# A change to a kernel

A Trainium2 kernel in raw Bass. Each change is traced through the code before it is run; then its result is given, and at the end why.

## The inputs

From the reference program:

~~~python
kernel_name = 'mk_seq_preln_d1_jaxref_r4_f75eec'
_drawn_inputs = setup_inputs
def setup_inputs(seed: int=0):
    np.random.seed(seed)
    _w = jnp.asarray
    def _L0_attn_setup():
        import jax, jax.numpy as jnp
        import numpy as np
        D_IN = 256
        D_OUT = 256
        key = jax.random.key(seed)
        kx, kq, kk, kv = jax.random.split(key, 4)
        x = jax.random.normal(kx, (4, 512, D_IN), dtype=jnp.float32)
        s = 1.0 / np.sqrt(D_IN)
        Wq = jax.random.uniform(kq, (D_IN, D_OUT), jnp.float32, -s, s)
        Wk = jax.random.uniform(kk, (D_IN, D_OUT), jnp.float32, -s, s)
        Wv = jax.random.uniform(kv, (D_IN, D_OUT), jnp.float32, -s, s)
        return {'x': x, 'Wq': Wq, 'Wk': Wk, 'Wv': Wv}
    _L0_attn_in = _L0_attn_setup()
    def _L0_ffn_setup():
        import jax, jax.numpy as jnp
        import numpy as np
        B, S, H = (2, 512, 256)
        E_ROUTED = 8
        TOP_K = 2
        I = 512
        key = jax.random.key(seed)
        ks = jax.random.split(key, 9)
        s = 0.02
        return {'x': jax.random.normal(ks[0], (B, S, H), dtype=jnp.float32), 'shared_gate': jax.random.normal(ks[1], (I, H), dtype=jnp.float32) * s, 'shared_up': jax.random.normal(ks[2], (I, H), dtype=jnp.float32) * s, 'shared_down': jax.random.normal(ks[3], (H, I), dtype=jnp.float32) * s, 'gate_w': jax.random.normal(ks[4], (E_ROUTED, H, I), dtype=jnp.float32) * s, 'up_w': jax.random.normal(ks[5], (E_ROUTED, H, I), dtype=jnp.float32) * s, 'down_w': jax.random.normal(ks[6], (E_ROUTED, I, H), dtype=jnp.float32) * s, 'router_w': jax.random.normal(ks[7], (E_ROUTED, H), dtype=jnp.float32) * s, 'routing_bias': jnp.zeros((E_ROUTED,), dtype=jnp.float32)}
    _L0_ffn_in = _L0_ffn_setup()
    _d = {'L0_attn_x': _L0_attn_in['x'], 'L0_attn_Wq': _L0_attn_in['Wq'], 'L0_attn_Wk': _L0_attn_in['Wk'], 'L0_attn_Wv': _L0_attn_in['Wv'], 'L0_ffn_shared_gate': _L0_ffn_in['shared_gate'], 'L0_ffn_shared_up': _L0_ffn_in['shared_up'], 'L0_ffn_shared_down': _L0_ffn_in['shared_down'], 'L0_ffn_gate_w': _L0_ffn_in['gate_w'], 'L0_ffn_up_w': _L0_ffn_in['up_w'], 'L0_ffn_down_w': _L0_ffn_in['down_w'], 'L0_ffn_router_w': _L0_ffn_in['router_w'], 'L0_ffn_routing_bias': _L0_ffn_in['routing_bias']}
    _x0 = _d['L0_attn_x']
    _d['L0_attn_x'] = jax.random.normal(jax.random.fold_in(jax.random.key(seed), 1), (8, 512, 256), dtype=_x0.dtype)
    del _x0
    return _d
def setup_inputs(seed=0):
    import zlib
    import numpy as np
    out = dict(_drawn_inputs(seed))
    spreads = {'L0_ffn_routing_bias': (0.0, 0.8)}
    factors = {'L0_ffn_gate_w': 3.398,
     'L0_ffn_up_w': 3.355,
     'L0_ffn_down_w': 3.355,
     'L0_ffn_router_w': 3.923,
     'L0_ffn_shared_gate': 2.858,
     'L0_ffn_shared_up': 2.692,
     'L0_ffn_shared_down': 2.703}
    for name, (base, spread) in spreads.items():
        noise = np.random.default_rng([zlib.crc32(name.encode()), seed]).standard_normal(out[name].shape)
        drawn = base * np.exp(spread * noise) if base else spread * noise
        out[name] = jnp.asarray(drawn.astype(out[name].dtype))
    for name, factor in factors.items():
        out[name] = (out[name] * factor).astype(out[name].dtype)
    return out
~~~

## The kernel

This version passes the check below. Parts that the changes do not touch are left out, as marked.

~~~python
from contextlib import ExitStack
import concourse.bass as bass
from concourse import mybir
F32 = mybir.dt.float32
F16 = mybir.dt.float16
BF16 = mybir.dt.bfloat16
I32 = mybir.dt.int32
ALU = mybir.AluOpType
ACT = mybir.ActivationFunctionType
X = mybir.AxisListType.X
ds = bass.ds
P = 128
B, S, D = 8, 512, 256
T = B * S
E, TOPK, I = 8, 2, 512
NB = S // P
KD = D // P
KI = I // P
NP = NB * (NB + 1) // 2
TT = 256
BLOCKS = (TOPK * T - E) // P + E
PAIRS = (TOPK * T // P - E) // 2
SINGLES = BLOCKS - 2 * PAIRS
TILES = PAIRS + (SINGLES + 1) // 2
TAB = PAIRS + SINGLES
EPS = 1e-5
WS = 16.0
NEG = -1e30
FAR = float(1 << 20)
MAT = KD * I
WJ = 3 * MAT
CH = WJ // 4
CHUNKS = 4
REG = T + P
SPARE = E * REG
ROWS = (E + 1) * REG
RW = 2 * D + 2 * (1 + E)
RC = RW // 2
SHARED = T // TT
assert PAIRS % 2 == 0 and TILES % 2 == 0 and SINGLES % 2 == 1
def wait(eng, sem, value):
    if isinstance(value, int) and value <= 0:
        return
    eng.wait_ge(sem, value)
def gate(eng, sem, value, passed):
    if isinstance(value, int) and value <= 0:
        return
    eng.wait_ge(sem, value)
    eng.sem_inc(passed, 1)
class Chain:
    def __init__(self, eng, sem, per, run):
        self.eng, self.sem, self.per, self.run, self.k = eng, sem, per, run, 0
    def then(self, ins):
        ins.then_inc(self.sem, 1)
        self.k += 1
        assert self.k <= self.per
        return ins
    def last(self):
        self.eng.wait_ge(self.sem, self.run * self.per + self.k)
def build(nc, x, wq_t, wk_t, wv, w_all, router, bias, out):
    with ExitStack() as ctx:
        ctx.enter_context(nc.allow_low_precision(reason="sums of whole numbers below 2^24, written as int32"))
        def sb(name, width, dt):
            return ctx.enter_context(nc.sbuf_tensor(name, [P, width], dt))
        def sem(name):
            return ctx.enter_context(nc.semaphore(name))
        rows = nc.dram_tensor("rows", [ROWS, RC], I32, kind="Internal").ap()
# ... lines 68 to 73 left out
        xn32 = sb("xn32", NB * D, F32)
# ... lines 75 to 83 left out
        th = sb("th", 2 * 2 * TT, F32)
# ... lines 85 to 122 left out
        aux = sb("aux", 2 * 2 * (1 + E), I32)
        start_tab = sb("start_tab", TAB + 2, I32)
        w_tab = sb("w_tab", TAB + 2, I32)
        ti = sb("ti", 2 * E, I32)
        tneg = sb("tneg", TAB, F32)
        xt = xn2t
        ysb = p32
        tabs = phl[:, :].bitcast(F32)
        tio, oh, ot = (tabs[:, i * PAIRS * E:(i + 1) * PAIRS * E] for i in range(3))
        tf = tabs[:, 3 * PAIRS * E:3 * PAIRS * E + 10 * E]
        tsum = tabs[:, 3 * PAIRS * E + 10 * E:3 * PAIRS * E + 10 * E + 2 * PAIRS]
        bank = [ctx.enter_context(nc.psum_tensor(f"bank{i}", [P, 512], F32)) for i in range(8)]
        G, U, Y = [bank[0], bank[2]], [bank[1], bank[3]], bank[4]
        PT0, PT1, PT2 = bank[5], bank[6], bank[7]
        T_BANK, V_BANK, S_BANK, PV_BANK = (PT0, PT1), (PT2, U[1]), (G[1], PT0, PT1, PT2), (PT1, PT2)
        PX_BANK = PT0
# ... lines 139 to 180 left out
        gu_mm = sem("gu_mm")
        f_tanh, f_sg, f_h, f_hi, f_lo = sem("f_tanh"), sem("f_sg"), sem("f_h"), sem("f_hi"), sem("f_lo")
        dn_mm = sem("dn_mm")
        y_read = sem("y_read")
        xt_in = [sem("xt_in0"), sem("xt_in1")]
        ax_in = [sem("ax_in0"), sem("ax_in1")]
        y_out = sem("y_out")
        out_done = sem("out_done")
        sp_past, pool_past, dve_past, act_past = (sem(f"{n}_past") for n in ("sp", "pool", "dve", "act"))
        R_STEPS = 13
        LN1_STEPS, LN2_STEPS = 7, 6
        T_STEPS, T2_STEPS = 19, 16
        ZERO_ROWS, ROWS_PER = 16, TOPK * NB * 16
        R_MASK = 7
        AX_LAST = 8 * PAIRS + 16 * (TILES - 2 - PAIRS)
        AW = 2 * (1 + E)
        def at(q):
            return q * (q + 1) // 2
        P32_AT, PHL_AT = (0, P, 4 * P, 0), (0, 8 * P, 2 * P, 8 * P)
        def blk(t3):
            return t3.rearrange("p (n d) -> p n d", n=NB)
        def w_ap(j, part, off, n):
            return w[:, ds(j * (2 * WJ) + (part * WJ + off), n)]
        PASSES = ((0, 0), (0, 1), (1, 0))
        block = ctx.enter_context(nc.Block())
        @block.sync
        def _(sp):
# ... lines 208 to 218 left out
            def w_load(chunk, slot):
                gate(sp, w_lo, chunk - 1, sp_past)
                sp.dma_start(wst[:, slot * CH:(slot + 1) * CH],
                             w_all[:, ds(chunk * CH, CH)]).then_inc(w_in[slot], 16)
            w_load(0, 0)
            w_load(1, 1)
            def x_load(b, done):
                sp.dma_start(blk(x1[:, b * NB * D:(b + 1) * NB * D]),
                             x[b * S:(b + 1) * S, :].rearrange("(n p) d -> p n d", p=P)).then_inc(done, 16)
            x_load(1, x_second)
            def xn_transpose(b):
                gate(sp, s_mm, NB * b, sp_past)
                gate(sp, xn_lo, b + 1, sp_past)
                sp.dma_start_transpose(xnt[:, :].rearrange("p (n r) -> p n r", r=P),
                                       xnrow[:, :]).then_inc(xnt_in, 16)
# ... lines 234 to 238 left out
            def out_base(b):
                gate(sp, y_read, 2 * b + 2, sp_past)
                sp.dma_start(out[ds(b * S, S), :].rearrange("(n p) d -> p n d", p=P),
                             blk(x1[:, ds(b * (NB * D), NB * D)])).then_inc(out_done, 16)
# ... lines 243 to 288 left out
            def free_rows(read):
                gate(sp, gu_mm, read, sp_past)
            def free_aux(used):
                gate(sp, y_out, used, sp_past)
            def load_tile(n, slot, read, used):
                row = sp.value_load(start_tab[0:1, ds(n, 1)], min_val=0, max_val=ROWS - TT)
                free_rows(read)
                sp.dma_start_transpose(
                    xt[:, slot * 4 * TT:(slot + 1) * 4 * TT].rearrange("p (c r) -> p c r", r=TT),
                    rows[ds(row, TT), 0:D].bitcast(F16)).then_inc(xt_in[slot], 16)
                free_aux(used)
                sp.dma_start(aux[:, slot * AW:(slot + 1) * AW].rearrange("p (a c) -> p a c", a=2),
                             rows[ds(row, TT), D:RC].rearrange("(a p) c -> p a c", p=P)
                             ).then_inc(ax_in[slot], 16)
            def load_blocks(n, slot, entry, blocks=2):
                found = [sp.value_load(start_tab[0:1, ds(entry + a, 1)], min_val=0, max_val=ROWS - P)
                         for a in range(blocks)]
                free_rows(n * 2 + (2 * SHARED - 2))
                for a, row in enumerate(found):
                    sp.dma_start_transpose(
                        xt[:, (slot * 2 + a) * 4 * P:(slot * 2 + a + 1) * 4 * P].rearrange("p (c r) -> p c r", r=P),
                        rows[ds(row, P), 0:D].bitcast(F16)).then_inc(xt_in[slot], 16)
                free_aux(n * 32 - 32)
                for a, row in enumerate(found):
                    sp.dma_start(aux[:, (slot * 2 + a) * (1 + E):(slot * 2 + a + 1) * (1 + E)],
                                 rows[ds(row, P), D:RC]).then_inc(ax_in[slot], 16)
            sp.wait_ge(tab, T_STEPS)
            sp.wait_ge(rows_in, ZERO_ROWS + B * ROWS_PER)
            load_tile(0, 0, 2 * SHARED - 4, 0)
# ... lines 318 to 320 left out
                for s in range(2):
                    load_tile(n + s, s, n * 2 + (2 * SHARED - 2 + 2 * s), n * 32 - (32 - 32 * s))
            sp.wait_ge(tab2, T2_STEPS)
            with sp.Fori(PAIRS, TILES - 2, 2) as n:
                for s in range(2):
                    load_blocks(n + s, s, n * 2 + (2 * s - PAIRS))
            load_blocks(TILES - 2, 0, TAB - 3)
            load_blocks(TILES - 1, 1, TAB - 1, blocks=1)
            sp.wait_ge(y_out, 32 * TILES - 16)
        @block.gpsimd
        def _(pool):
            cc = nc.gpsimd
            steps = [0]
            def const(ins):
                ins.then_inc(c_rdy, 1)
                steps[0] += 1
            def const_wait():
                pool.wait_ge(c_rdy, steps[0])
            const(cc.iota(tokidx[:, :], pattern=[[P, B * NB]], base=0, channel_multiplier=1))
            pool.wait_ge(c_dve, 1)
            cc.iota(xrow[0][:, 0:RW].bitcast(I32)[:, D:D + 1], pattern=[[0, 1]], base=T,
                    channel_multiplier=1).then_inc(c_pad, 1)
# ... lines 343 to 361 left out
            def rstd_of(i, lns, steps, run, rdy):
                pool.wait_ge(lns, run * steps + 6)
                cc.tensor_tensor(rstd[i][:, :], ve[i][:, :], halves[:, :], ALU.pow).then_inc(rdy, 1)
            def xn_low(b):
                pool.wait_ge(xn_hi, b + 1)
                cc.tensor_tensor(xnrow[:, :].rearrange("p (n c) -> p n c", n=NB)[:, :, D:2 * D], blk(xn32[:, :]),
                                 xnrow[:, :].rearrange("p (n c) -> p n c", n=NB)[:, :, 0:D],
                                 ALU.subtract).then_inc(xn_lo, 1)
            def w_low(g, slot, j, c):
                gate(pool, w_hi, g + 1, pool_past)
                cc.tensor_tensor(w[:, ds(j * (2 * WJ) + (WJ + c * CH), CH)], wst[:, slot * CH:(slot + 1) * CH],
                                 w[:, ds(j * (2 * WJ) + c * CH, CH)], ALU.subtract).then_inc(w_lo, 1)
            def put_idx(b, par):
                if par == 0:
                    pool.wait_ge(rows_in, ZERO_ROWS)
                cc.tensor_copy(xrow[par][:, :].bitcast(I32).rearrange("p (n c) -> p n c", n=NB)[:, :, D],
                               tokidx[:, ds(b * NB, NB)]).then_inc(idx_put, 1)
            def scatter(b, par, k):
                gate(pool, sidx_rdy, b + 1, pool_past)
                gate(pool, xrow_in, b * 16 + 16, pool_past)
                gate(pool, idx_put, b + 1, pool_past)
                for n in range(NB):
                    cc.indirect_dma_start(
                        rows, bass.IndirectOffsetOnAxis(ap=sidx[:, k * NB + n:k * NB + n + 1], axis=0),
                        xrow[par][:, n * RW:(n + 1) * RW].bitcast(I32), None).then_inc(rows_in, 16)
# ... lines 387 to 422 left out
            for q in range(NB):
                pool.wait_ge(pt_in[q], 16 * B)
            cc.iota(tio.rearrange("p (t e) -> p t e", t=PAIRS), pattern=[[1, PAIRS], [0, E]],
                    base=0, channel_multiplier=0, **imp).then_inc(tio_rdy, 1)
            put_idx(B - 1, (B - 1) % 2)
            for k in range(TOPK):
                scatter(B - 1, (B - 1) % 2, k)
            def y_add(n, slot, cnt, single=False, blocks=2):
                gate(pool, y_read, n + (SHARED + 1), pool_past)
                gate(pool, ax_in[slot], cnt, pool_past)
                for a in range(blocks):
                    if a == 0 or single:
                        gate(pool, y_out, n * 32 + 16 * a, pool_past)
                    cc.indirect_dma_start(
                        out, bass.IndirectOffsetOnAxis(
                            ap=aux[:, slot * AW + a * (1 + E):slot * AW + a * (1 + E) + 1], axis=0),
                        ysb[:, (slot * 2 + a) * D:(slot * 2 + a + 1) * D], None,
                        compute_op=ALU.add).then_inc(y_out, 16)
            pool.wait_ge(out_done, 16 * B)
            pool.wait_ge(dump_in, 16)
            y_add(0, 0, 16)
            with pool.Fori(1, PAIRS - 1, 2) as n:
                for s in range(2):
                    y_add(n + s, (1 + s) % 2, n * 8 + (8 + 16 * s))
            y_add(PAIRS - 1, 1, 8 * PAIRS)
            with pool.Fori(PAIRS, TILES - 2, 2) as n:
                for s in range(2):
                    y_add(n + s, s, n * 16 + (32 - 8 * PAIRS), single=True)
            y_add(TILES - 2, 0, AX_LAST + 32, single=True)
            y_add(TILES - 1, 1, AX_LAST + 16, blocks=1)
        @block.scalar
        def _(act):
            a = nc.scalar
            def copy(o, i, scale=1.0):
                return a.activation(o, i, ACT.Copy, scale=scale)
            def w_split(g, slot, cnt, j, c):
                piece = wst[:, slot * CH:(slot + 1) * CH]
                act.wait_ge(w_in[slot], cnt)
                copy(piece, piece, WS).then_inc(w_scaled, 1)
                gate(act, w_scaled, g + 1, act_past)
                copy(w[:, ds(j * (2 * WJ) + c * CH, CH)], piece).then_inc(w_hi, 1)
            def xn_normalise(b):
                gate(act, ln1, b * LN1_STEPS + LN1_STEPS, act_past)
# ... lines 466 to 473 left out
            def xn_high(b):
                act.wait_ge(xn_put, b + 1)
                if isinstance(b, int) and b < 2:
                    wait(act, xnt_in, 16 * b)
                else:
                    gate(act, xn2t_in, 32 * b - 32, act_past)
                    act.wait_ge(xrow_in, 16 * b - 16)
                copy(xnrow[:, :].rearrange("p (n c) -> p n c", n=NB)[:, :, 0:D], blk(xn32[:, :])).then_inc(xn_hi, 1)
# ... lines 482 to 491 left out
            def ffn_half(t, half, inline=False):
                tanh(t, half, inline)
                split_h(t, half, inline)
            def tanh(t, half, inline=False):
                act.wait_ge(gu_mm, t * 2 + half + 1)
                if not inline:
                    act.wait_ge(f_lo, t * 2 - 2 + half + 1)
                a.activation(th[:, half * 512:(half + 1) * 512], G[half][:, :], ACT.Tanh,
                             scale=0.5 / WS).then_inc(f_tanh, 1)
            def split_h(t, half, inline=False):
                act.wait_ge(f_h, t * 2 + half + 1)
                if not inline:
                    act.wait_ge(dn_mm, t * 2 - 2 + half + 1)
                copy(h[:, half * 512:(half + 1) * 512], th[:, half * 512:(half + 1) * 512]).then_inc(f_hi, 1)
            def xn2_high(b, par, h2):
                if h2 == 0:
                    act.wait_ge(xnt_in, 16 * B if isinstance(b, int) and b == B - 1 else 16 * b + 32)
                act.wait_ge(xn2_put, NB * b + 2 * h2 + 2)
                copy(xnrow[:, :].rearrange("p (n c) -> p n c", n=NB)[:, 2 * h2:2 * h2 + 2, 0:D],
                     blk(xn32[:, :])[:, 2 * h2:2 * h2 + 2]).then_inc(xn2_hi, 1)
# ... lines 512 to 580 left out
            act.wait_ge(lg_read, B)
            a.activation(ez[:, :], z[:, :], ACT.Exp, scale=-1.0).then_inc(r_exp, 1)
            for t in (SHARED - 2, SHARED - 1):
                for half in range(2):
                    ffn_half(t, half)
            def y_copy(n, slot, cnt, free, single=False, blocks=2):
                entries = [n * 2 + (a - PAIRS) for a in range(blocks)] if single else [n]
                found = [act.value_load(w_tab[0:1, ds(i, 1)], min_val=0, max_val=E) for i in entries]
                gate(act, ax_in[slot], cnt, act_past)
                gate(act, y_out, free, act_past)
                gate(act, dn_mm, n * 2 + (2 * SHARED + blocks), act_past)
                for c in range(blocks):
                    j = found[c if single else 0]
                    ins = a.activation(ysb[:, (slot * 2 + c) * D:(slot * 2 + c + 1) * D], Y[:, c * D:(c + 1) * D],
                                       ACT.Copy, scale=aux[:, :].bitcast(F32)[
                                           :, ds(j + (slot * AW + c * (1 + E)), 1)])
                ins.then_inc(y_read, 1)
            def tile(n, before=None, single=False, halves_=2):
                ffn_half(n + SHARED, 0)
                if before is not None:
                    y_copy(n - 1, *before, single=single)
                if halves_ == 2:
                    ffn_half(n + SHARED, 1)
            act.wait_ge(tab, T_STEPS)
            tile(0)
            tile(1, (0, 16, 0))
            tile(2, (1, 16, 0))
            with act.Fori(3, PAIRS - 1, 2) as n:
                for s in range(2):
                    tile(n + s, (s, n * 8 + 8, n * 32 - (64 - 32 * s)))
            for n in (PAIRS - 1, PAIRS):
                tile(n, ((n - 1) % 2, 16 * ((n - 1) // 2 + 1), 32 * (n - 2)))
            act.wait_ge(tab2, T2_STEPS)
            with act.Fori(PAIRS + 1, TILES - 1, 2) as n:
                for s in range(2):
                    tile(n + s, (s, n * 16 + (16 - 8 * PAIRS), n * 32 - (64 - 32 * s)), single=True)
            n = TILES - 1
            tile(n, (0, AX_LAST + 32, 32 * (n - 2)), single=True, halves_=1)
            y_copy(n, 1, AX_LAST + 16, 32 * (n - 1), single=True, blocks=1)
        @block.vector
        def _(dve):
            d = nc.vector
# ... lines 623 to 625 left out
            d.memset(cumh[:, :], 0.0).then_inc(c_dve, 1)
            def low(o, full, hi, scale=None):
                if scale is None:
                    return d.tensor_tensor(o, full, hi, ALU.subtract)
                return d.scalar_tensor_tensor(out=o, in0=full, scalar=scale, in1=hi, op0=ALU.mult, op1=ALU.subtract)
            def stats_of(i, lns, steps, run, src, chain=None):
                c = Chain(dve, lns, steps, run)
                for n in range(NB):
                    ins = d.bn_stats(stats[:, 6 * n:6 * n + 6], src(n))
                c.then(ins)
                aggregate(i, c)
                return c
            def aggregate(i, c):
                gate(dve, c.sem, c.run * c.per + 1, dve_past)
                for n in range(NB):
                    c.then(d.bn_aggr(mv[i][:, 2 * n:2 * n + 2], stats[:, 6 * n:6 * n + 6]))
                c.last()
                c.then(d.tensor_scalar(ve[i][:, :], mv[i][:, :].rearrange("p (n c) -> p n c", c=2)[:, :, 1],
                                       EPS, None, ALU.add))
            def shift_of(run, c):
                dve.wait_ge(rstd1_rdy, run + 1)
                c.then(d.scalar_tensor_tensor(out=nmr[:, :], in0=mv[0][:, :].rearrange("p (n c) -> p n c", c=2)[:, :, 0],
                                              scalar=-1.0, in1=rstd[0][:, :], op0=ALU.mult, op1=ALU.mult))
            def x_of(b):
                return lambda i: x1[:, ds(b * (NB * D) + i * D, D)]
# ... lines 651 to 671 left out
            def read_logits(r, o=Y):
                dve.wait_ge(lg_mm, r + 1)
                d.scalar_tensor_tensor(out=z[:, :], in0=o[:, 0:NB * E], scalar=1.0 / WS, in1=biases[:, :],
                                       op0=ALU.mult, op1=ALU.add).then_inc(lg_read, 1)
# ... lines 676 to 689 left out
            def one_hots(r, c):
                c.then(d.tensor_copy(idxf[:, :].rearrange("p (k n) -> p k n", k=TOPK),
                                     ix8[:, :].rearrange("p (n e) -> p e n", e=E)[:, 0:TOPK, :])); c.last()
                c.then(d.tensor_tensor(b3(one_hot), eidx[:, :].unsqueeze(1).to_broadcast([P, TOPK * NB, E]),
                                       idxf[:, :].unsqueeze(2).to_broadcast([P, TOPK * NB, E]), ALU.is_equal)); c.last()
                c.then(d.tensor_tensor(mask[:, :], one_hot[:, 0:NB * E], one_hot[:, NB * E:2 * NB * E], ALU.add))
                assert c.k == R_MASK
# ... lines 697 to 711 left out
            def places(r):
                dve.wait_ge(px_mm, r + 1)
                d.tensor_tensor(pos[:, :], PX_BANK[:, 0:NB * E], base[:, :], ALU.add).then_inc(px_dve, 1)
                d.tensor_copy(cumh[:, :], cum[:, :]).then_inc(px_dve, 1)
            def row_numbers(r):
# ... lines 717 to 721 left out
                dve.wait_ge(rows_in, ROWS_PER * r + ZERO_ROWS)
                d.tensor_reduce(sidx[:, :], b3(pm), X, ALU.add).then_inc(sidx_rdy, 1)
            def ffn_half(t, half):
                g, u = G[half], U[half]
                tb = th[:, half * 512:(half + 1) * 512]
                dve.wait_ge(f_tanh, t * 2 + half + 1)
                d.scalar_tensor_tensor(out=tb, in0=tb, scalar=1.0, in1=g[:, :], op0=ALU.add,
                                       op1=ALU.mult).then_inc(f_sg, 1)
                dve.wait_ge(f_sg, t * 2 + half + 1)
                d.scalar_tensor_tensor(out=tb, in0=tb, scalar=0.5 / (WS * WS), in1=u[:, :], op0=ALU.mult,
                                       op1=ALU.mult).then_inc(f_h, 1)
            def ffn_low(t, half):
                tb = th[:, half * 512:(half + 1) * 512]
                dve.wait_ge(f_hi, t * 2 + half + 1)
                low(h[:, (2 + half) * 512:(3 + half) * 512], tb, h[:, half * 512:(half + 1) * 512]).then_inc(f_lo, 1)
            def add_shared(t, blk0):
                dve.wait_ge(dn_mm, t * 2 + 2)
                o = x1[:, ds(blk0 * D, 2 * D)]
                d.scalar_tensor_tensor(out=o, in0=Y[:, :], scalar=1.0 / WS, in1=o, op0=ALU.mult,
                                       op1=ALU.add).then_inc(y_read, 1)
            def ln2_put(b, h2):
                if h2 == 0:
                    dve.wait_ge(xn_lo, b + 2 if not isinstance(b, int) or b < B - 1 else B)
                    dve.wait_ge(rstd2_rdy, b + 1)
                for i in (2 * h2, 2 * h2 + 1):
                    d.tensor_scalar(xn32[:, i * D:(i + 1) * D], x_of(b)(i), mv[1][:, 2 * i:2 * i + 1],
                                    rstd[1][:, i:i + 1], ALU.subtract, ALU.mult).then_inc(xn2_put, 1)
            def ln2_low(b, par, h2):
                dve.wait_ge(xn2_hi, 2 * b + h2 + 1)
                r0 = xnrow[:, :].rearrange("p (n c) -> p n c", n=NB)[:, 2 * h2:2 * h2 + 2]
                low(r0[:, :, D:2 * D], blk(xn32[:, :])[:, 2 * h2:2 * h2 + 2], r0[:, :, 0:D]).then_inc(xn2_lo, 1)
# ... lines 753 to 763 left out
                def p_low(q):
                    n = (q + 1) * P
                    dve.wait_ge(p_hi, NB * b + q + 1)
                    low(phl[:, PHL_AT[q] + n:PHL_AT[q] + 2 * n], p32[:, P32_AT[q]:P32_AT[q] + n],
                        phl[:, PHL_AT[q]:PHL_AT[q] + n]).then_inc(p_lo, 1)
# ... lines 769 to 810 left out
                def second_products():
                    ffn_low(tb, 0)
                    add_shared(ta, b * NB - NB)
                    ffn_low(tb, 1)
# ... lines 815 to 846 left out
            CF, INC, PREV, VAL, TMP, ONE, STEP, NBL, BASE, USED = (r_(i) for i in range(10))
            CNT = PT2[0:1, 0:E]
# ... lines 849 to 897 left out
            table_of_singles()
            def tile(n, shared_before=False):
                t = n + SHARED
                ffn_half(t, 0)
                if shared_before:
                    add_shared(SHARED - 1, T // P - 2)
                ffn_low(t, 0)
                ffn_half(t, 1)
                ffn_low(t, 1)
            tile(0, True)
            with dve.Fori(1, TILES - 1) as n:
                tile(n)
            ffn_half(SHARED + TILES - 1, 0)
            ffn_low(SHARED + TILES - 1, 0)
        @block.tensor
        def _(pe):
            mm = nc.tensor.matmul
# ... lines 915 to 924 left out
            def gate_up(t, half, j, moving, shape3, covered=False):
                if not covered:
                    pe.wait_ge(f_h, t * 2 - 2 + half + 1)
                for m, o in enumerate((G[half], U[half])):
                    for i in range(2):
                        dst = o[:, i * TT:(i + 1) * TT]
                        if shape3:
                            dst = dst.rearrange("p (n r) -> p n r", r=P)
                        cnt = 0
                        for k in range(KD):
                            for ws, ms in PASSES:
                                ins = mm(dst, w_ap(j, ws, m * MAT + k * I + (2 * half + i) * P, P),
                                         moving(ms * KD + k), start=(cnt == 0), stop=(cnt == 3 * KD - 1))
                                cnt += 1
                ins.then_inc(gu_mm, 1)
            def down(t, j, covered=False):
                if not covered:
                    pe.wait_ge(y_read, t)
                cnt = 0
                for half in range(2):
                    pe.wait_ge(f_lo, t * 2 + half + 1)
                    for i in (2 * half, 2 * half + 1):
                        for hs, ws in PASSES:
                            for a in range(2):
                                ins = mm(Y[:, a * D:(a + 1) * D],
                                         h[:, (hs * KI + i) * TT + a * P:(hs * KI + i) * TT + (a + 1) * P],
                                         w_ap(j, ws, 2 * MAT + i * D, D), start=(cnt == 0),
                                         stop=(cnt == 6 * KI - 1), skip_group_check=True)
                                cnt += 1
                    ins.then_inc(dn_mm, 1)
# ... lines 955 to 991 left out
            def half_batch(src4, i):
                return lambda c: src4[:, 2 * i:2 * i + 2, c, :]
# ... lines 994 to 1061 left out
            pe.wait_ge(px_dve, 3 * B)
            mm(PT2[:, 0:E], ones[:, :], cumh[:, :], start=True, stop=True).then_inc(cnt_mm, 1)
            gate_up(tb, 0, 0, half_batch(xn4, 1), True)
            down(ta, 0)
            gate_up(tb, 1, 0, half_batch(xn4, 1), True)
            def expert(entry):
                return pe.value_load(w_tab[0:1, ds(entry, 1)], min_val=0, max_val=E)
            def block_gate_up(t, a, j, slot):
                pe.wait_ge(f_h, t * 2 - 2 + a + 1)
                for m, o in enumerate((G[a], U[a])):
                    for i in range(KI):
                        cnt = 0
                        for k in range(KD):
                            for ws, ms in PASSES:
                                c = (slot * 2 + a) * 4 + ms * KD + k
                                ins = mm(o[:, i * P:(i + 1) * P], w_ap(j, ws, m * MAT + k * I + i * P, P),
                                         xt[:, c * P:(c + 1) * P], start=(cnt == 0), stop=(cnt == 3 * KD - 1))
                                cnt += 1
                ins.then_inc(gu_mm, 1)
            def block_down(t, js):
                pe.wait_ge(y_read, t)
                for a, j in enumerate(js):
                    pe.wait_ge(f_lo, t * 2 + a + 1)
                    cnt = 0
                    for i in range(KI):
                        for hs, ws in PASSES:
                            ins = mm(Y[:, a * D:(a + 1) * D],
                                     h[:, (2 * hs + a) * 2 * TT + i * P:(2 * hs + a) * 2 * TT + (i + 1) * P],
                                     w_ap(j, ws, 2 * MAT + i * D, D), start=(cnt == 0),
                                     stop=(cnt == 3 * KI - 1))
                            cnt += 1
                    ins.then_inc(dn_mm, 1)
            def tile(n, slot, cnt, j, j_before):
                t = n + SHARED
                moving = lambda c: xt[:, (slot * 4 + c) * TT:(slot * 4 + c + 1) * TT]
                pe.wait_ge(xt_in[slot], cnt)
                gate_up(t, 0, j, moving, False)
                down(t - 1, expert(n - 1) if j_before is None else j_before)
                gate_up(t, 1, j, moving, False)
            def block_tile(n, slot, cnt, blocks=2, after_pair=False):
                t = n + SHARED
                entry = n * 2 - PAIRS
                pe.wait_ge(xt_in[slot], cnt)
                block_gate_up(t, 0, expert(entry), slot)
                if after_pair:
                    down(t - 1, expert(PAIRS - 1))
                else:
                    block_down(t - 1, [expert(entry - 2), expert(entry - 1)])
                if blocks == 2:
                    block_gate_up(t, 1, expert(entry + 1), slot)
            pe.wait_ge(tab, T_STEPS)
            pe.wait_ge(w_lo, (E + 1) * CHUNKS)
            tile(0, 0, 16, expert(0), 0)
# ... lines 1115 to 1118 left out
                tile(n + 1, 0, n * 8 + 24, j_next, j)
            tile(PAIRS - 1, 1, 8 * PAIRS, expert(PAIRS - 1), None)
            pe.wait_ge(tab2, T2_STEPS)
            block_tile(PAIRS, 0, 8 * PAIRS + 32, after_pair=True)
            with pe.Fori(PAIRS + 1, TILES - 1, 2) as n:
                block_tile(n, 1, n * 16 + (16 - 8 * PAIRS))
                block_tile(n + 1, 0, n * 16 + (48 - 8 * PAIRS))
            block_tile(TILES - 1, 1, AX_LAST + 16, blocks=1)
            block_down(SHARED + TILES - 1, [expert(TAB - 1)])
def kernel(**inputs):
    import numpy as np
    import concourse.bacc as bacc
    from concourse.bass_utils import run_bass_kernel_spmd
    g = lambda n: np.asarray(inputs[n])
    nc = bacc.Bacc("TRN2", target_bir_lowering=False, num_devices=1)
    def up(a):
        return a.reshape(KD, P, I).transpose(1, 0, 2).reshape(P, KD * I)
    def down(a):
        return a.reshape(KI, P, D).transpose(1, 0, 2).reshape(P, KI * D)
    cols = [up(g("L0_ffn_shared_gate").T), up(g("L0_ffn_shared_up").T), down(g("L0_ffn_shared_down").T)]
    for e in range(E):
        cols += [up(g("L0_ffn_gate_w")[e]), up(g("L0_ffn_up_w")[e]), down(g("L0_ffn_down_w")[e])]
    arrays = {
        "x": np.ascontiguousarray(g("L0_attn_x").reshape(T, D)),
        "wq_t": np.ascontiguousarray(g("L0_attn_Wq").T),
        "wk_t": np.ascontiguousarray(g("L0_attn_Wk").T),
        "wv": np.ascontiguousarray(g("L0_attn_Wv")),
        "w_all": np.ascontiguousarray(np.concatenate(cols, axis=1)),
        "router": np.ascontiguousarray(g("L0_ffn_router_w").T),
        "bias": np.ascontiguousarray(g("L0_ffn_routing_bias")),
    }
    aps = {n: nc.dram_tensor(n, a.shape, F32, kind="ExternalInput").ap() for n, a in arrays.items()}
    out = nc.dram_tensor("out", (T + P, D), F32, kind="ExternalOutput").ap()
    build(nc, **aps, out=out)
    r = run_bass_kernel_spmd(nc, [arrays], core_ids=[0])
    return r.results[0]["out"][:T].reshape(B, S, D)
~~~

## The check

Each version is built for the chip and then run in the instruction-level simulator with its race detector on. The run must end, and the outputs must be finite and agree with the reference within bounds. A version can fail by a data race, a semaphore race, a deadlock, NaN or inf, wrong values, a read of memory that it has not written, or a refusal by the build. The simulator fills memory that was never written with NaN and refuses most reads of bytes that still belong to an earlier tile.

## Change 1, to the kernel above

~~~diff
--- before.py
+++ after.py
@@ -21,7 +21,6 @@
 BLOCKS = (TOPK * T - E) // P + E
 PAIRS = (TOPK * T // P - E) // 2
 SINGLES = BLOCKS - 2 * PAIRS
-TILES = PAIRS + (SINGLES + 1) // 2
 TAB = PAIRS + SINGLES
 EPS = 1e-5
 WS = 16.0
@@ -37,7 +36,8 @@
 RW = 2 * D + 2 * (1 + E)
 RC = RW // 2
 SHARED = T // TT
-assert PAIRS % 2 == 0 and TILES % 2 == 0 and SINGLES % 2 == 1
+FFN0 = SHARED + PAIRS
+assert PAIRS % 2 == 0 and SINGLES % 2 == 1
 def wait(eng, sem, value):
     if isinstance(value, int) and value <= 0:
         return
@@ -126,12 +126,15 @@
         ti = sb("ti", 2 * E, I32)
         tneg = sb("tneg", TAB, F32)
         xt = xn2t
+        aux_b = xn32
+        ht = v
         ysb = p32
         tabs = phl[:, :].bitcast(F32)
         tio, oh, ot = (tabs[:, i * PAIRS * E:(i + 1) * PAIRS * E] for i in range(3))
         tf = tabs[:, 3 * PAIRS * E:3 * PAIRS * E + 10 * E]
         tsum = tabs[:, 3 * PAIRS * E + 10 * E:3 * PAIRS * E + 10 * E + 2 * PAIRS]
         bank = [ctx.enter_context(nc.psum_tensor(f"bank{i}", [P, 512], F32)) for i in range(8)]
+        YB = (bank[4], bank[5])
         G, U, Y = [bank[0], bank[2]], [bank[1], bank[3]], bank[4]
         PT0, PT1, PT2 = bank[5], bank[6], bank[7]
         T_BANK, V_BANK, S_BANK, PV_BANK = (PT0, PT1), (PT2, U[1]), (G[1], PT0, PT1, PT2), (PT1, PT2)
@@ -184,6 +187,8 @@
         y_read = sem("y_read")
         xt_in = [sem("xt_in0"), sem("xt_in1")]
         ax_in = [sem("ax_in0"), sem("ax_in1")]
+        aux_b_in, now_put = sem("aux_b_in"), sem("now_put")
+        ht_in = [sem("ht_in0"), sem("ht_in1")]
         y_out = sem("y_out")
         out_done = sem("out_done")
         sp_past, pool_past, dve_past, act_past = (sem(f"{n}_past") for n in ("sp", "pool", "dve", "act"))
@@ -192,7 +197,6 @@
         T_STEPS, T2_STEPS = 19, 16
         ZERO_ROWS, ROWS_PER = 16, TOPK * NB * 16
         R_MASK = 7
-        AX_LAST = 8 * PAIRS + 16 * (TILES - 2 - PAIRS)
         AW = 2 * (1 + E)
         def at(q):
             return q * (q + 1) // 2
@@ -300,18 +304,23 @@
                 sp.dma_start(aux[:, slot * AW:(slot + 1) * AW].rearrange("p (a c) -> p a c", a=2),
                              rows[ds(row, TT), D:RC].rearrange("(a p) c -> p a c", p=P)
                              ).then_inc(ax_in[slot], 16)
-            def load_blocks(n, slot, entry, blocks=2):
-                found = [sp.value_load(start_tab[0:1, ds(entry + a, 1)], min_val=0, max_val=ROWS - P)
-                         for a in range(blocks)]
-                free_rows(n * 2 + (2 * SHARED - 2))
-                for a, row in enumerate(found):
-                    sp.dma_start_transpose(
-                        xt[:, (slot * 2 + a) * 4 * P:(slot * 2 + a + 1) * 4 * P].rearrange("p (c r) -> p c r", r=P),
-                        rows[ds(row, P), 0:D].bitcast(F16)).then_inc(xt_in[slot], 16)
-                free_aux(n * 32 - 32)
-                for a, row in enumerate(found):
-                    sp.dma_start(aux[:, (slot * 2 + a) * (1 + E):(slot * 2 + a + 1) * (1 + E)],
-                                 rows[ds(row, P), D:RC]).then_inc(ax_in[slot], 16)
+            def load_block(b, slot):
+                row = sp.value_load(start_tab[0:1, ds(b + PAIRS, 1)], min_val=0, max_val=ROWS - P)
+                free_rows(b + (2 * FFN0 - 1))
+                sp.dma_start_transpose(
+                    xt[:, slot * 4 * TT:slot * 4 * TT + 4 * P].rearrange("p (c r) -> p c r", r=P),
+                    rows[ds(row, P), 0:D].bitcast(F16)).then_inc(xt_in[slot], 16)
+            def load_aux(b):
+                row = sp.value_load(start_tab[0:1, ds(b + PAIRS, 1)], min_val=0, max_val=ROWS - P)
+                sp.dma_start(aux_b[:, ds(b * (1 + E), 1 + E)],
+                             rows[ds(row, P), D:RC].bitcast(F32)).then_inc(aux_b_in, 16)
+            def h_transpose(b, slot):
+                if not isinstance(b, int) or b > 1:
+                    gate(sp, dn_mm, b + (2 * FFN0 - 1), sp_past)
+                gate(sp, f_lo, b + (2 * FFN0 + 1), sp_past)
+                sp.dma_start_transpose(
+                    ht[:, slot * 8 * P:(slot + 1) * 8 * P].rearrange("p (c r) -> p c r", r=P),
+                    h[:, slot * 4 * TT:(slot + 1) * 4 * TT]).then_inc(ht_in[slot], 16)
             sp.wait_ge(tab, T_STEPS)
             sp.wait_ge(rows_in, ZERO_ROWS + B * ROWS_PER)
             load_tile(0, 0, 2 * SHARED - 4, 0)
@@ -321,12 +330,21 @@
                 for s in range(2):
                     load_tile(n + s, s, n * 2 + (2 * SHARED - 2 + 2 * s), n * 32 - (32 - 32 * s))
             sp.wait_ge(tab2, T2_STEPS)
-            with sp.Fori(PAIRS, TILES - 2, 2) as n:
+            load_block(0, 0)
+            load_block(1, 1)
+            with sp.Fori(0, SINGLES) as b:
+                load_aux(b)
+            for b in range(2):
+                load_block(b + 2, b)
+                h_transpose(b, b)
+            with sp.Fori(2, SINGLES - 3, 2) as b:
                 for s in range(2):
-                    load_blocks(n + s, s, n * 2 + (2 * s - PAIRS))
-            load_blocks(TILES - 2, 0, TAB - 3)
-            load_blocks(TILES - 1, 1, TAB - 1, blocks=1)
-            sp.wait_ge(y_out, 32 * TILES - 16)
+                    load_block(b + (2 + s), s)
+                    h_transpose(b + s, s)
+            load_block(SINGLES - 1, 0)
+            for b in range(SINGLES - 3, SINGLES):
+                h_transpose(b, b % 2)
+            sp.wait_ge(y_out, 32 * PAIRS + 16 * SINGLES)
         @block.gpsimd
         def _(pool):
             cc = nc.gpsimd
@@ -427,17 +445,25 @@
             put_idx(B - 1, (B - 1) % 2)
             for k in range(TOPK):
                 scatter(B - 1, (B - 1) % 2, k)
-            def y_add(n, slot, cnt, single=False, blocks=2):
+            def y_add(n, slot, cnt):
                 gate(pool, y_read, n + (SHARED + 1), pool_past)
                 gate(pool, ax_in[slot], cnt, pool_past)
-                for a in range(blocks):
-                    if a == 0 or single:
-                        gate(pool, y_out, n * 32 + 16 * a, pool_past)
+                gate(pool, y_out, n * 32, pool_past)
+                for a in range(2):
                     cc.indirect_dma_start(
                         out, bass.IndirectOffsetOnAxis(
                             ap=aux[:, slot * AW + a * (1 + E):slot * AW + a * (1 + E) + 1], axis=0),
                         ysb[:, (slot * 2 + a) * D:(slot * 2 + a + 1) * D], None,
                         compute_op=ALU.add).then_inc(y_out, 16)
+            def y_add_block(b, slot):
+                now = aux[:, slot * AW:slot * AW + 1]
+                cc.tensor_copy(now, aux_b[:, :].bitcast(I32)[:, ds(b * (1 + E), 1)]).then_inc(now_put, 1)
+                gate(pool, now_put, b + 1, pool_past)
+                gate(pool, y_read, b + (FFN0 + 1), pool_past)
+                gate(pool, y_out, b * 16 + 32 * PAIRS, pool_past)
+                cc.indirect_dma_start(
+                    out, bass.IndirectOffsetOnAxis(ap=now, axis=0),
+                    ysb[:, slot * 2 * D:(slot * 2 + 1) * D], None, compute_op=ALU.add).then_inc(y_out, 16)
             pool.wait_ge(out_done, 16 * B)
             pool.wait_ge(dump_in, 16)
             y_add(0, 0, 16)
@@ -445,11 +471,11 @@
                 for s in range(2):
                     y_add(n + s, (1 + s) % 2, n * 8 + (8 + 16 * s))
             y_add(PAIRS - 1, 1, 8 * PAIRS)
-            with pool.Fori(PAIRS, TILES - 2, 2) as n:
+            pool.wait_ge(aux_b_in, 16 * SINGLES)
+            with pool.Fori(0, SINGLES - 1, 2) as b:
                 for s in range(2):
-                    y_add(n + s, s, n * 16 + (32 - 8 * PAIRS), single=True)
-            y_add(TILES - 2, 0, AX_LAST + 32, single=True)
-            y_add(TILES - 1, 1, AX_LAST + 16, blocks=1)
+                    y_add_block(b + s, s)
+            y_add_block(SINGLES - 1, 0)
         @block.scalar
         def _(act):
             a = nc.scalar
@@ -583,24 +609,41 @@
             for t in (SHARED - 2, SHARED - 1):
                 for half in range(2):
                     ffn_half(t, half)
-            def y_copy(n, slot, cnt, free, single=False, blocks=2):
-                entries = [n * 2 + (a - PAIRS) for a in range(blocks)] if single else [n]
-                found = [act.value_load(w_tab[0:1, ds(i, 1)], min_val=0, max_val=E) for i in entries]
+            def y_copy(n, slot, cnt, free):
+                j = act.value_load(w_tab[0:1, ds(n, 1)], min_val=0, max_val=E)
                 gate(act, ax_in[slot], cnt, act_past)
                 gate(act, y_out, free, act_past)
-                gate(act, dn_mm, n * 2 + (2 * SHARED + blocks), act_past)
-                for c in range(blocks):
-                    j = found[c if single else 0]
+                gate(act, dn_mm, n * 2 + (2 * SHARED + 2), act_past)
+                for c in range(2):
                     ins = a.activation(ysb[:, (slot * 2 + c) * D:(slot * 2 + c + 1) * D], Y[:, c * D:(c + 1) * D],
                                        ACT.Copy, scale=aux[:, :].bitcast(F32)[
                                            :, ds(j + (slot * AW + c * (1 + E)), 1)])
                 ins.then_inc(y_read, 1)
-            def tile(n, before=None, single=False, halves_=2):
+            def tile(n, before=None):
                 ffn_half(n + SHARED, 0)
                 if before is not None:
-                    y_copy(n - 1, *before, single=single)
-                if halves_ == 2:
-                    ffn_half(n + SHARED, 1)
+                    y_copy(n - 1, *before)
+                ffn_half(n + SHARED, 1)
+            def block_h(b, slot):
+                act.wait_ge(gu_mm, b + (2 * FFN0 + 1))
+                act.wait_ge(f_lo, b + (2 * FFN0 - 1))
+                a.activation(th[:, slot * 512:(slot + 1) * 512], G[slot][:, :], ACT.Tanh,
+                             scale=0.5 / WS).then_inc(f_tanh, 1)
+                act.wait_ge(f_h, b + (2 * FFN0 + 1))
+                if isinstance(b, int) and b < 2:
+                    act.wait_ge(dn_mm, 2 * FFN0)
+                else:
+                    act.wait_ge(ht_in[slot], b * 8 - 8 * slot)
+                copy(h[:, slot * 1024:slot * 1024 + 512], th[:, slot * 512:(slot + 1) * 512]).then_inc(f_hi, 1)
+            def y_copy_block(b, slot):
+                j = act.value_load(w_tab[0:1, ds(b + PAIRS, 1)], min_val=0, max_val=E)
+                if isinstance(b, int) and b == 0:
+                    gate(act, y_out, 32 * (PAIRS - 1), act_past)
+                else:
+                    gate(act, y_out, b * 16 + (32 * PAIRS - 16), act_past)
+                gate(act, dn_mm, b + (2 * FFN0 + 1), act_past)
+                a.activation(ysb[:, slot * 2 * D:(slot * 2 + 1) * D], YB[slot][:, 0:D], ACT.Copy,
+                             scale=aux_b[:, ds(j + b * (1 + E), 1)]).then_inc(y_read, 1)
             act.wait_ge(tab, T_STEPS)
             tile(0)
             tile(1, (0, 16, 0))
@@ -608,15 +651,21 @@
             with act.Fori(3, PAIRS - 1, 2) as n:
                 for s in range(2):
                     tile(n + s, (s, n * 8 + 8, n * 32 - (64 - 32 * s)))
-            for n in (PAIRS - 1, PAIRS):
-                tile(n, ((n - 1) % 2, 16 * ((n - 1) // 2 + 1), 32 * (n - 2)))
+            n = PAIRS - 1
+            tile(n, ((n - 1) % 2, 16 * ((n - 1) // 2 + 1), 32 * (n - 2)))
             act.wait_ge(tab2, T2_STEPS)
-            with act.Fori(PAIRS + 1, TILES - 1, 2) as n:
+            y_copy(n, 1, 8 * PAIRS, 32 * (n - 1))
+            block_h(0, 0)
+            block_h(1, 1)
+            act.wait_ge(aux_b_in, 16 * SINGLES)
+            block_h(2, 0)
+            y_copy_block(0, 0)
+            with act.Fori(3, SINGLES, 2) as b:
                 for s in range(2):
-                    tile(n + s, (s, n * 16 + (16 - 8 * PAIRS), n * 32 - (64 - 32 * s)), single=True)
-            n = TILES - 1
-            tile(n, (0, AX_LAST + 32, 32 * (n - 2)), single=True, halves_=1)
-            y_copy(n, 1, AX_LAST + 16, 32 * (n - 1), single=True, blocks=1)
+                    block_h(b + s, 1 - s)
+                    y_copy_block(b + (s - 2), 1 - s)
+            for b in range(SINGLES - 2, SINGLES):
+                y_copy_block(b, b % 2)
         @block.vector
         def _(dve):
             d = nc.vector
@@ -722,14 +771,17 @@
                 dve.wait_ge(rows_in, ROWS_PER * r + ZERO_ROWS)
                 d.tensor_reduce(sidx[:, :], b3(pm), X, ALU.add).then_inc(sidx_rdy, 1)
             def ffn_half(t, half):
+                h_of(t * 2 + half + 1, half)
+            def h_of(count, half):
                 g, u = G[half], U[half]
                 tb = th[:, half * 512:(half + 1) * 512]
-                dve.wait_ge(f_tanh, t * 2 + half + 1)
+                dve.wait_ge(f_tanh, count)
                 d.scalar_tensor_tensor(out=tb, in0=tb, scalar=1.0, in1=g[:, :], op0=ALU.add,
                                        op1=ALU.mult).then_inc(f_sg, 1)
-                dve.wait_ge(f_sg, t * 2 + half + 1)
+                dve.wait_ge(f_sg, count)
                 d.scalar_tensor_tensor(out=tb, in0=tb, scalar=0.5 / (WS * WS), in1=u[:, :], op0=ALU.mult,
                                        op1=ALU.mult).then_inc(f_h, 1)
+                return tb
             def ffn_low(t, half):
                 tb = th[:, half * 512:(half + 1) * 512]
                 dve.wait_ge(f_hi, t * 2 + half + 1)
@@ -905,10 +957,18 @@
                 ffn_half(t, 1)
                 ffn_low(t, 1)
             tile(0, True)
-            with dve.Fori(1, TILES - 1) as n:
+            with dve.Fori(1, PAIRS) as n:
                 tile(n)
-            ffn_half(SHARED + TILES - 1, 0)
-            ffn_low(SHARED + TILES - 1, 0)
+            def block_h(b, slot):
+                i = b + (2 * FFN0 + 1)
+                tb = h_of(i, slot)
+                dve.wait_ge(f_hi, i)
+                low(h[:, slot * 1024 + 512:(slot + 1) * 1024], tb,
+                    h[:, slot * 1024:slot * 1024 + 512]).then_inc(f_lo, 1)
+            with dve.Fori(0, SINGLES - 1, 2) as b:
+                for s in range(2):
+                    block_h(b + s, s)
+            block_h(SINGLES - 1, 0)
         @block.tensor
         def _(pe):
             mm = nc.tensor.matmul
@@ -1066,31 +1126,31 @@
             gate_up(tb, 1, 0, half_batch(xn4, 1), True)
             def expert(entry):
                 return pe.value_load(w_tab[0:1, ds(entry, 1)], min_val=0, max_val=E)
-            def block_gate_up(t, a, j, slot):
-                pe.wait_ge(f_h, t * 2 - 2 + a + 1)
-                for m, o in enumerate((G[a], U[a])):
-                    for i in range(KI):
-                        cnt = 0
-                        for k in range(KD):
-                            for ws, ms in PASSES:
-                                c = (slot * 2 + a) * 4 + ms * KD + k
-                                ins = mm(o[:, i * P:(i + 1) * P], w_ap(j, ws, m * MAT + k * I + i * P, P),
-                                         xt[:, c * P:(c + 1) * P], start=(cnt == 0), stop=(cnt == 3 * KD - 1))
-                                cnt += 1
+            def block_gate_up(b, slot):
+                j = expert(b + PAIRS)
+                pe.wait_ge(xt_in[slot], b * 8 + (8 * PAIRS + 16 - 8 * slot))
+                pe.wait_ge(f_h, b + (2 * FFN0 - 1))
+                for m, o in enumerate((G[slot], U[slot])):
+                    cnt = 0
+                    for k in range(KD):
+                        for xs, ws in PASSES:
+                            c = slot * 8 + xs * KD + k
+                            ins = mm(o[:, :], xt[:, c * P:(c + 1) * P], w_ap(j, ws, m * MAT + k * I, I),
+                                     start=(cnt == 0), stop=(cnt == 3 * KD - 1))
+                            cnt += 1
                 ins.then_inc(gu_mm, 1)
-            def block_down(t, js):
-                pe.wait_ge(y_read, t)
-                for a, j in enumerate(js):
-                    pe.wait_ge(f_lo, t * 2 + a + 1)
-                    cnt = 0
-                    for i in range(KI):
-                        for hs, ws in PASSES:
-                            ins = mm(Y[:, a * D:(a + 1) * D],
-                                     h[:, (2 * hs + a) * 2 * TT + i * P:(2 * hs + a) * 2 * TT + (i + 1) * P],
-                                     w_ap(j, ws, 2 * MAT + i * D, D), start=(cnt == 0),
-                                     stop=(cnt == 3 * KI - 1))
-                            cnt += 1
-                    ins.then_inc(dn_mm, 1)
+            def block_down(b, slot):
+                j = expert(b + PAIRS)
+                pe.wait_ge(ht_in[slot], b * 8 + (16 - 8 * slot))
+                pe.wait_ge(y_read, FFN0 if isinstance(b, int) and b == 0 else b + (FFN0 - 1))
+                cnt = 0
+                for i in range(KI):
+                    for hs, ws in PASSES:
+                        c = slot * 8 + hs * KI + i
+                        ins = mm(YB[slot][:, 0:D], ht[:, c * P:(c + 1) * P], w_ap(j, ws, 2 * MAT + i * D, D),
+                                 start=(cnt == 0), stop=(cnt == 3 * KI - 1))
+                        cnt += 1
+                ins.then_inc(dn_mm, 1)
             def tile(n, slot, cnt, j, j_before):
                 t = n + SHARED
                 moving = lambda c: xt[:, (slot * 4 + c) * TT:(slot * 4 + c + 1) * TT]
@@ -1098,17 +1158,6 @@
                 gate_up(t, 0, j, moving, False)
                 down(t - 1, expert(n - 1) if j_before is None else j_before)
                 gate_up(t, 1, j, moving, False)
-            def block_tile(n, slot, cnt, blocks=2, after_pair=False):
-                t = n + SHARED
-                entry = n * 2 - PAIRS
-                pe.wait_ge(xt_in[slot], cnt)
-                block_gate_up(t, 0, expert(entry), slot)
-                if after_pair:
-                    down(t - 1, expert(PAIRS - 1))
-                else:
-                    block_down(t - 1, [expert(entry - 2), expert(entry - 1)])
-                if blocks == 2:
-                    block_gate_up(t, 1, expert(entry + 1), slot)
             pe.wait_ge(tab, T_STEPS)
             pe.wait_ge(w_lo, (E + 1) * CHUNKS)
             tile(0, 0, 16, expert(0), 0)
@@ -1119,12 +1168,17 @@
                 tile(n + 1, 0, n * 8 + 24, j_next, j)
             tile(PAIRS - 1, 1, 8 * PAIRS, expert(PAIRS - 1), None)
             pe.wait_ge(tab2, T2_STEPS)
-            block_tile(PAIRS, 0, 8 * PAIRS + 32, after_pair=True)
-            with pe.Fori(PAIRS + 1, TILES - 1, 2) as n:
-                block_tile(n, 1, n * 16 + (16 - 8 * PAIRS))
-                block_tile(n + 1, 0, n * 16 + (48 - 8 * PAIRS))
-            block_tile(TILES - 1, 1, AX_LAST + 16, blocks=1)
-            block_down(SHARED + TILES - 1, [expert(TAB - 1)])
+            block_gate_up(0, 0)
+            down(FFN0 - 1, expert(PAIRS - 1))
+            block_gate_up(1, 1)
+            block_gate_up(2, 0)
+            block_down(0, 0)
+            with pe.Fori(3, SINGLES, 2) as b:
+                for s in range(2):
+                    block_gate_up(b + s, 1 - s)
+                    block_down(b + (s - 2), 1 - s)
+            for b in range(SINGLES - 2, SINGLES):
+                block_down(b, b % 2)
 def kernel(**inputs):
     import numpy as np
     import concourse.bacc as bacc
~~~

### Trace

1. The hunks in order.
 - Constants: `TILES` goes; `FFN0 = SHARED + PAIRS` arrives.
 - Names: `aux_b = xn32`, `ht = v`, `YB = (bank[4], bank[5])`.
 - Semaphores: `aux_b_in`, `now_put`, `ht_in[2]`. `AX_LAST` goes.
 - sync: `load_blocks` becomes `load_block`, `load_aux`, `h_transpose`; new loops and a new expression for the final `y_out` count.
 - gpsimd: `y_add` loses `single`; `y_add_block` copies an index into `aux`.
 - scalar: `block_h` and `y_copy_block`; `y_copy` of the last pair moves.
 - vector: `h_of`, `block_h`, shorter pair loop.
 - tensor: `block_gate_up` swaps operands, `block_down` reads `ht`; `block_tile` goes.

2. Constants. T=4096, BLOCKS=8184//128+8=71, PAIRS=28, SINGLES=15, TAB=43, SHARED=16, FFN0=44. After pair tile 27 (t=43), `gu_mm`, `f_h`, `f_lo`, `dn_mm` each end at 88 and `y_read` at 44. Block b then brings the first four to 89+b and `y_read` to 45+b. Any name `TILES` left behind? Every printed use is replaced; no printed line still reads it.

3. `load_block`. The slot of b must have been read by its previous user. `free_rows(b + 87)`: b=0 waits 87, and slot 0's tile 26 ended at 32+54=86. b=1 waits 88, where tile 27 ended. b=2 waits 89, block 0's gate/up. b=14 waits 101, block 12. The destination is four chunks at `slot * 1024`, read in `block_gate_up` as `c = slot * 8 + xs * KD + k`, c at most slot*8+3. They agree.

4. PE's `xt_in` counts. Fourteen pair tiles per slot leave 224. b=0: 0+240=240; b=1: 8+240-8=240; b=2: 256; b=14: 112+240=352=224+8*16. Two transposes of one slot cannot overlap in the count, since the next needs the previous block's `gu_mm`.

5. Gate/up operands. Stationary is `xt` chunk [128 k, 128 rows], moving is `w_ap(j, ws, m * MAT + k * I, I)`, 512 columns, output one full bank. The Trainium skill puts the limit of one matmul at 512 fp32 columns in one bank, so it is legal. `up` lays a matrix out as KD pieces of width I, so `k * I` is the right start. The three passes pair hi/hi, x hi/w lo, x lo/w hi. Reuse of G and U: `f_h >= b+87` gives 87 and 88 for the two halves of tile 27, then block b-2. The `f_h` instruction comes after the tanh and both DVE reads.

6. `th` and `h`. ACT `block_h` waits `gu_mm >= 89+b` and `f_lo >= 87+b`, so `th[slot]` is free of block b-2's `low`. DVE `h_of(89+b)` uses `f_tanh`, `f_sg`, `f_h` at that count. ACT then writes `h[slot*1024 : +512]`. Could this hit h columns still read by pair tile 27? For b below 2, `dn_mm >= 88` says `down(43)` is finished. Later, `ht_in[slot] >= 8b - 8 slot`: b=2 gives 16, b=3 gives 16, b=14 gives 112, the seventh transpose of slot 0. DVE's low part is behind `f_hi`, hence behind the same wait.

7. `h_transpose` and `block_down`. The source is [128 rows, 1024], eight chunks: hi 0..3, lo 4..7; `c = slot * 8 + hs * KI + i` matches. Source readiness: `f_lo >= 89+b`. Destination free: for b>1 `dn_mm >= b+87` is block b-2's down. PE waits `ht_in` 16, 16, 32 ... b=14: 128, eight transposes of slot 0. `ht` needs 2048 two-byte columns in `v`. The declaration of `v` is left out, so its width and dtype stay unseen. The values of one batch in hi and lo are 2*NB*D = 2048 columns, which fits that use, but this is not a proof. `v`'s attention reads lie long before PE's pair tiles, whose `gu_mm` SP has waited on.

8. Are transposes a danger to each other? Both sorts are issued by SP, one stream; the Trainium skill warns of corruption between different streams, so this pairing is outside that condition.

9. PSUM for Y. `YB[0]` is bank 4, `YB[1]` bank 5 (PT0). Down(0) waits `y_read >= 44`, the copy of tile 27 out of bank 4. Down(1) also waits 44; bank 5's printed old reader is `places`, which DVE runs ahead of the pair tiles whose `f_h` PE has met. Down(2) waits 45, block 0's copy. Each is one group with `start` on its first matmul in its own bank. ACT reads one bank while PE fills the other.

10. `aux_b`. 15*9=135 fp32 columns of xn32's 1024. `D:RC` is 9 columns. Are xn32's earlier readers done? SP waits `rows_in` in full before the pairs; `scatter` is gated on `xrow_in`, the copy of the normalised rows. The line that fills `xrow` is left out, in xn2_transpose; its input comes from `ln2_low`, the last reader printed. All fifteen DMAs share `aux_b_in`, but the only waits are for the total 240, so no partial count is trusted.

11. `y_add_block`. It overwrites `aux` column `slot*18` before its own waits. Is an earlier indirect DMA still reading that offset? b=0, slot 0: last reader is tile 26; `y_add(27)` gated on `y_out >= 864` = 27*32. b=1, slot 1: last reader tile 27; block 0 gated on 896. b=2: block 1 gated on 912, which includes block 0. b=14: block 13 waited 1104, block 12 included. `now_put` reaches b+1 before the DMA, which covers the copy. ACT's reads of that region for tile 27 precede `y_read` 44, also waited.

12. `ysb`. ACT block 0 waits `y_out >= 864` (tile 26, slot 0); block 1 waits 896 (tile 27, slot 1); block 2 waits 912 (block 0). Pool reads after `y_read >= 45+b`. Scale is `aux_b[:, j + 9b]`, the column of the expert in fp32, as in the row layout.

13. Loop trips and queue cycles. PE: gate/up 0, down(43), gate/up 1, 2, down 0, then (3,1),(4,2)...(14,12), then 13, 14. ACT: h 0, 1, 2, copy 0, then the same pattern. SP: loads 2..3 with transposes 0..1, loop b=2..10 gives loads 4..13 and transposes 2..11, then load 14, transposes 12..14. DVE: 0..13, then 14. Cycle test: gate/up 3 needs load 3, behind transpose 0, which needs `f_lo` 89; ACT and DVE need only gate/up 0 and `dn_mm` 88. `y_copy(27)` needs `dn_mm` 88, behind gate/up 0, which waits on none of it. Transpose 2 needs down 0, needing transpose 0 and `y_read` 44. Load 4 needs gate/up 2, ahead of down 0 on PE. At the end, transpose 14 needs down 12, issued after gate/up 14, whose load precedes it. No cycle appears. SP's last wait is 28*32+15*16=1136, exactly the adds issued.

14. Weighing. Printed counts agree at first, middle and last trips. The riskiest new access is the reuse of `v` as `ht`: order is closed by `gate(sp, f_lo, b + (2 * FFN0 + 1), sp_past)` and the `dn_mm` gate, while width and dtype rest on an unprinted declaration. Next is the early write of `now`, closed by the preceding block's `y_out` gate. The forecast is a pass, with a build refusal or a hidden alias as the remainder.

Verdict before the run: it passes the check (chance of passing: 83 in 100).

### Result

The version passed the check.

## Why change 1 passed

A near version failed with a semaphore race:

~~~text
SemaphoreRace: Activation (I-2281) waits for semaphore $179 y_out >= 880, which can be met by Pool (I-1222) (incremented it to 848), Pool (I-1225) (incremented it to 864), Pool (I-1236) (incremented it to 880) and also by Pool (I-1222) (incremented it to 848), Pool (I-1225) (incremented it to 864), Pool (I-1239) (incremented it to 896): on hardware the wait may pass after either.
~~~

From that version to this one:

~~~diff
--- before.py
+++ after.py
@@ -659,10 +659,11 @@
             block_h(1, 1)
             act.wait_ge(aux_b_in, 16 * SINGLES)
-            with act.Fori(2, SINGLES - 1, 2) as b:
+            block_h(2, 0)
+            y_copy_block(0, 0)
+            with act.Fori(3, SINGLES, 2) as b:
                 for s in range(2):
-                    block_h(b + s, s)
-                    y_copy_block(b + (s - 2), s)
-            block_h(SINGLES - 1, 0)
-            for b in range(SINGLES - 3, SINGLES):
+                    block_h(b + s, 1 - s)
+                    y_copy_block(b + (s - 2), 1 - s)
+            for b in range(SINGLES - 2, SINGLES):
                 y_copy_block(b, b % 2)
         @block.vector
@@ -1171,10 +1172,11 @@
             down(FFN0 - 1, expert(PAIRS - 1))
             block_gate_up(1, 1)
-            with pe.Fori(2, SINGLES - 1, 2) as b:
+            block_gate_up(2, 0)
+            block_down(0, 0)
+            with pe.Fori(3, SINGLES, 2) as b:
                 for s in range(2):
-                    block_gate_up(b + s, s)
-                    block_down(b + (s - 2), s)
-            block_gate_up(SINGLES - 1, 0)
-            for b in range(SINGLES - 3, SINGLES):
+                    block_gate_up(b + s, 1 - s)
+                    block_down(b + (s - 2), 1 - s)
+            for b in range(SINGLES - 2, SINGLES):
                 block_down(b, b % 2)
 def kernel(**inputs):
~~~

The easiest place to break is the first reuse of `ysb` by a block. Pair tile 27's `y_add` issues two indirect DMAs, each `then_inc(y_out, 16)`, with no wait between them. They start once `y_out` is 864 (27 × 32), so 880 does not show that a given one of them is done.

`y_copy_block` writes the usual wait as `b * 16 + (32 * PAIRS - 16)`, which for block 0 is 880. Its branch `isinstance(b, int) and b == 0` waits `32 * (PAIRS - 1)` = 864 instead. That total needs every add through tile 26, because tile 27's adds are gated on 864. It suffices: block 0 uses slot 0, last read for tile 26.

In the near version block 0 was reached as `y_copy_block(b + (s - 2), s)` inside `Fori(2, SINGLES - 1, 2)`. There `b` is a loop value, so the branch was not taken and Activation waited for 880. The message says so: `y_out >= 880` can be met through I-1236 or through I-1239. The peeled `y_copy_block(0, 0)` passes a Python int. The loop then begins at block 1, whose wait, 896, needs both adds of tile 27.

The rule, from the message, is that a wait must not be one that an increment it does not count can also meet, when that increment is ordered neither after the wait nor after the increments it counts.

On a chip. No chip run of this version is shown, and a pass in the simulator leaves that open.

The trace in hindsight. The forecast was right. Step 12 decided it: it has 864, 896 and 912 for blocks 0, 1 and 2. It does not say why 864 is needed where the general formula gives 880, and neither it nor step 13 says that the peeled call makes block 0 an int. Step 14 ranks the reuse of `v` and the early write of `now` above this wait, so the real risk is closed only by its value. Step 7 rested on the unprinted declaration of `v`, and step 10 partly on the left-out fill of `xrow`; the pass settles both for the simulator.

To carry over. When a helper picks a wait by `isinstance(b, int)`, check for each special index whether its call passes a Python int or a loop value. Then check whether the general formula there falls between two unordered increments.
